# A change to a kernel

A Trainium2 kernel in raw Bass. Each change is traced through the code before it is run; then its result is given, and at the end why.

## The inputs

The reference program's inputs, by name, type and shape:

~~~text
L0_attn_x: float32 [4, 1024, 256]
L0_attn_Wq: float32 [256, 1024]
L0_attn_Wk: float32 [256, 1024]
L0_attn_Wv: float32 [256, 1024]
L0_attn_W_pre_th: float32 [16, 16]
L0_attn_W_post_th: float32 [16, 16]
L0_attn_mem_k: float32 [16, 4, 64]
L0_attn_mem_v: float32 [16, 4, 64]
L0_attn_head_scale_params: float32 [1, 16, 1, 1]
L0_attn_Wg: float32 [256, 1024]
L0_attn_bg: float32 [1024]
L0_attn_Wo: float32 [1024, 256]
L0_ffn_W_fc: float32 [1024, 256]
L0_ffn_ln_w: float32 [1024]
L0_ffn_ln_b: float32 [1024]
L0_ffn_W_proj: float32 [256, 1024]
~~~

## The kernel

This version passes the check below. Parts that the changes do not touch are left out, as marked.

~~~python
import math
import numpy as np
import concourse.bass as bass
import concourse.mybir as mybir
from contextlib import ExitStack
B, N, DIM = 4, 1024, 256
H, DH = 16, 64
MEM, TOPK = 4, 64
HID = 1024
P = 128
DC = DIM // P
FC = HID // P
HP = H // 2
# ... lines 14 to 17 left out
IB = N // P
R8 = P // H
TPB = P // R8
TPH = TPB // 2
JW = MEM + N
# ... lines 23 to 29 left out
DRING = 2
RING = 6
FAST_IB = 2
DAMP = (0.95, 0.65)
SMALL = 2.0 ** -50
# ... lines 35 to 37 left out
def width(ib):
    return MEM + P * (ib + 1)
def pieces(n):
    k = -(-n // 512)
    cuts = [n * i // k for i in range(k + 1)]
    return list(zip(cuts[:-1], cuts[1:]))
# ... lines 44 to 84 left out
def build(nc, x, Wq, Wk, Wv, pre_th, post_th, mem_kT, mem_v, hs_col, Wg, bg_col, Wo, WfcT, lnw_col, lnb_col, WpT,
# ... lines 86 to 96 left out
    with ExitStack() as top:
        def sb(name, shape):
            return top.enter_context(nc.sbuf_tensor(name, shape, F32))
        ps = [top.enter_context(nc.psum_tensor(f"bank{i}", [P, 512], F32)) for i in range(8)]
        ident = sb("ident", [P, P])
        ones = sb("ones", [P, P])
        eps = sb("eps", [P, 1])
        mkT = sb("mkT", [P, HP * MEM])
        with ExitStack() as ctx:
            ffn_w = ctx.enter_context(nc.sbuf_tensor("ffn_w1", [P, FFN_W], F32))
# ... lines 107 to 112 left out
        with ExitStack() as ctx:
            ffn_w = ctx.enter_context(nc.sbuf_tensor("ffn_w2", [P, FFN_W], F32))
# ... lines 115 to 120 left out
def weights_setup(nc, ps, ident, blocks, ones, ffn_w, wd, eps, ident_c, blocks_c, WfcT, WpT, lnw_col, lnb_col):
    Wfc, Wp, Bsum, Csum = ffn_views(ffn_w)
    with ExitStack() as ctx:
# ... lines 124 to 135 left out
        s = semaphores(nc, ctx, "w", dict(load=1, asum=1, ones=1, tot=1, link=1, wp=1, sums=1, done=1, kept=1))
# ... lines 137 to 157 left out
        def _(pe):
            pe.wait_ge(s["ones"], 1)
            pe.wait_ge(s["asum"], 2)
            nc.tensor.matmul(ps[0][:, 0:2], ones[:], asum[:], start=True, stop=True).then_inc(s["tot"], 1)
# ... lines 162 to 164 left out
            for c in range(FC):
                last = nc.tensor.matmul(ps[2][:, 0:DIM], ones[:], wb[:, c, :], start=(c == 0), stop=(c == FC - 1))
            last.then_inc(s["sums"], 1)
        @block.vector
        def _(dve):
# ... lines 170 to 176 left out
            nc.vector.memset(ones[:], 1.0).then_inc(s["ones"], 1)
# ... lines 178 to 188 left out
            for c in range(FC):
                nc.vector.tensor_scalar(wb[:, c, :], tern[:, c * DIM:(c + 1) * DIM], lnb[:, c:c + 1], None, ALU.mult)
                last = nc.vector.tensor_scalar(Wp[:, c, 0:DIM], tern[:, c * DIM:(c + 1) * DIM], lnw[:, c:c + 1], None,
                                               ALU.mult)
            last.then_inc(s["wp"], 2)
            dve.wait_ge(s["sums"], 1)
            nc.vector.tensor_copy(Bsum, ps[1][:, 0:DIM]).then_inc(s["done"], 1)
            nc.vector.tensor_copy(Csum, ps[2][:, 0:DIM]).then_inc(s["done"], 1)
def token_stage(nc, consts, tag, src, dst, qkv=None, wd=None):
    ps, ident, ones, ffn_w, eps = consts
    Wfc, Wp, Bsum, Csum = ffn_views(ffn_w)
    with ExitStack() as ctx:
# ... lines 201 to 271 left out
        def _(pe):
# ... lines 273 to 278 left out
            with pe.Fori(0, B) as b:
                for u in range(U):
                    n = u
                    def turn(k):
                        pe.wait_ge(s["xn"], (n * LNS + k + 1) * TT)
                        for c in range(DC):
                            for t in range(TT):
                                last = nc.tensor.transpose(ps[c][:, t * P:(t + 1) * P],
                                                           xn[:, t, c * P:(c + 1) * P], ident[:])
                        last.then_inc(s["tr"], 1)
                        pe.wait_ge(s["xnT"], (n * LNS + k + 1) * DC)
                    turn(0)
                    for h in range(FC):
                        if h >= 2:
                            pe.wait_ge(s["gelu"], n * FC + h - 1)
                        for c in range(DC):
                            last = nc.tensor.matmul(ps[2 + h % 2][:], Wfc[:, c, h * P:(h + 1) * P], xnT[:, c, :],
                                                    start=(c == 0), stop=(c == DC - 1))
                        last.then_inc(s["hid"], 1)
                    pe.wait_ge(s["gelu"], (n + 1) * FC)
                    pe.wait_ge(s["sq"], (n + 1) * FC)
                    for t in range(TT):
                        for h in range(FC):
                            nc.tensor.matmul(ps[4 + t][:, 0:DIM + 1], gT[:, h, t * P:(t + 1) * P], Wp[:, h, :],
                                             start=(h == 0), stop=(h == FC - 1))
                        for h in range(FC):
                            last = nc.tensor.matmul(ps[4 + t][:, DIM + 1:DIM + 2], g2T[:, h, t * P:(t + 1) * P],
                                                    ones[:, 0:1], start=(h == 0), stop=(h == FC - 1))
                        last.then_inc(s["out"], 1)
# ... lines 308 to 310 left out
                    for c in range(QC + 1):
                        if c < QC:
                            if c >= 2:
                                pe.wait_ge(s["qk"], n * QC + c - 1)
                            for k in range(DC):
                                last = nc.tensor.matmul(ps[c % 2][:],
                                                        W4[:, c // HP, k, (c % HP) * P:(c % HP + 1) * P],
                                                        xnT[:, k, :], start=(k == 0), stop=(k == DC - 1))
                            last.then_inc(s["proj"], 1)
# ... lines 320 to 325 left out
                    for c in range(HP):
                        if c >= 2:
                            pe.wait_ge(s["sig"], n * HP + c - 1)
                        for k in range(DC):
                            last = nc.tensor.matmul(ps[4 + c % 2][:], W4[:, 3, k, c * P:(c + 1) * P], xnT[:, k, :],
                                                    start=(k == 0), stop=(k == DC - 1))
                        last.then_inc(s["gate"], 1)
                    for c in range(VC):
# ... lines 334 to 336 left out
                        for k in range(DC):
                            last = nc.tensor.matmul(ps[6 + c % 2][:], xnT[:, k, t * P:(t + 1) * P],
                                                    W4[:, 2, k, h * 512:(h + 1) * 512], start=(k == 0),
                                                    stop=(k == DC - 1))
                        last.then_inc(s["val"], 1)
# ... lines 342 to 344 left out
        def _(act):
            if qkv:
                act.wait_ge(s["w_in"], 112)
                nc.scalar.activation(msq[:], mraw[:], ACT.Square).then_inc(s["memk"], 1)
                act.wait_ge(s["memk"], 2)
                nc.scalar.activation(mrt[:], ps[3][:, 0:HP * MEM], ACT.Sqrt).then_inc(s["memk"], 1)
            with act.Fori(0, B) as b:
                for u in range(U):
                    n = u
                    def norm(k):
# ... lines 355 to 358 left out
                        for c in range(DC):
                            nc.scalar.activation(xnT[:, c, :], ps[c][:], ACT.Copy).then_inc(s["xnT"], 1)
# ... lines 361 to 365 left out
                    nc.scalar.activation(f["hstd"][:], f["nv"][:], ACT.Sqrt, bias=eps[:, 0:1],
                                         scale=-1.0).then_inc(s["hstd"], 1)
# ... lines 368 to 370 left out
                    for c in range(QC + 1):
                        if c < QC:
# ... lines 373 to 375 left out
                            nc.scalar.activation(sq[:, c % 2, :], ps[c % 2][:], ACT.Square).then_inc(s["square"], 1)
# ... lines 377 to 390 left out
        def _(pool):
            with pool.Fori(0, B) as b:
                for u in range(U):
                    n = u
                    for h in range(FC):
                        pool.wait_ge(s["gelu"], n * FC + h + 1)
                        nc.gpsimd.tensor_tensor(g2T[:, h, :], gT[:, h, :], gT[:, h, :], ALU.mult).then_inc(s["sq"], 1)
                    if not qkv:
                        continue
                    for c in range(HP):
# ... lines 401 to 403 left out
                        nc.gpsimd.tensor_scalar(gs[:, c % 2, :], sg[:, c % 2, :], hs[:, c:c + 1], None,
                                                ALU.mult).then_inc(s["gs"], 1)
# ... lines 406 to 409 left out
        def _(dve):
# ... lines 411 to 417 left out
            if qkv:
# ... lines 419 to 423 left out
                nc.vector.tensor_tensor(mkT[:], mraw[:], msq[:], ALU.mult)
            with dve.Fori(0, B) as b:
                for u in range(U):
                    n = u
                    def norm(k):
# ... lines 429 to 434 left out
                        for t in range(TT):
                            nc.vector.tensor_scalar(xn[:, t, :], X[:, u, t, :], f["mv"][:, t, 0:1],
                                                    f["rstd"][:, t:t + 1], ALU.subtract, ALU.mult).then_inc(s["xn"], 1)
                    dve.wait_ge(s["x_in"][u], 16)
                    norm(0)
                    for t in range(TT):
                        dve.wait_ge(s["out"], n * TT + t + 1)
                        link(nc.vector.tensor_scalar(f["st"][:, t, :], ps[4 + t][:, DIM:DIM + 2], 1.0 / HID, None,
                                                     ALU.mult))
                    link(nc.vector.tensor_scalar(f["nmu"][:], f["st"][:, :, 0], -1.0, None, ALU.mult))
                    link(nc.vector.tensor_tensor(f["nv"][:], f["st"][:, :, 0], f["st"][:, :, 0], ALU.mult))
                    nc.vector.tensor_tensor(f["nv"][:], f["nv"][:], f["st"][:, :, 1],
                                            ALU.subtract).then_inc(s["hstat"], 1)
                    dve.wait_ge(s["hstd"], n + 1)
                    link(nc.vector.reciprocal(f["hrstd"][:], f["hstd"][:]))
                    for t in range(TT):
                        link(nc.vector.scalar_tensor_tensor(out=f["t1"][:, t], in0=Bsum, scalar=f["nmu"][:, t:t + 1],
                                                            in1=ps[4 + t][:, 0:DIM], op0=ALU.mult, op1=ALU.add))
                        link(nc.vector.scalar_tensor_tensor(out=f["t2"][:, t], in0=f["t1"][:, t],
                                                            scalar=f["hrstd"][:, t:t + 1], in1=Csum,
                                                            op0=ALU.mult, op1=ALU.add))
                        nc.vector.scalar_tensor_tensor(out=X[:, u, t], in0=f["t2"][:, t], scalar=0.5,
                                                       in1=X[:, u, t], op0=ALU.mult, op1=ALU.add).then_inc(s["res"], 1)
                    dve.wait_ge(s["res"], (n + 1) * TT)
                    if qkv:
                        norm(1)
                        for c in range(QC):
# ... lines 462 to 466 left out
                            nc.vector.scalar_tensor_tensor(out=qn[:, c % 2, :], in0=ps[c % 2][:],
                                                           scalar=QK_SCALE if c < HP else 1.0, in1=ri[:, c % 2, :],
                                                           op0=ALU.mult, op1=ALU.mult).then_inc(s["qk"], 1)
# ... lines 470 to 476 left out
                        dve.wait_ge(s["v_st"][0], 16 * (n + 1) * (VC // 2))
                        dve.wait_ge(s["v_st"][1], 16 * (n + 1) * (VC // 2))
                end_round(s, dve, b)
def attention(nc, ps, mkT, ones, qd, kd, gd, vd, x1d, x2d, sd, pre_th, post_th, mem_v, Wo_d, delta_c, mask_c,
              guess_c):
    S = IB * TPB
    MPC = [len(pieces(width(s // TPB))) for s in range(S)]
# ... lines 484 to 489 stand in the diff
    FAST = FAST_IB * TPB
    SQ = [(i - FAST + 1 if i >= FAST and k == 0 else 0) for i in range(S) for k in range(MPC[i])]
    TWO = IB // 2 - 1
    ATO = [(TWO + 1) * (hb % 2) if hb // 2 < TWO else 0 for hb in range(2 * IB)]
    with ExitStack() as ctx:
        def sb(name, shape, dt=F32):
            return ctx.enter_context(nc.sbuf_tensor(name, shape, dt))
        kT = sb("kT", [P, HP, JW])
        V = sb("V", [P, IB, INNER])
# ... lines 499 to 501 left out
        Sn = sb("Sn", [P, SNR, JW])
        Sg = sb("Sg", [P, DRING, JW])
        D = sb("D", [P, RING, JW])
        SG = sb("SG", [P, 2, JW])
        W = sb("W", [P, 2, JW])
        junk = sb("junk", [P, JW], mybir.dt.bfloat16)
        E = sb("E", [P, 2, JW])
        AT = sb("AT", [P, IB + 1, H, P // 2])
        UT = sb("UT", [P, HP, P])
        Wo = sb("Wo", [P, HP, DIM])
        x1 = sb("x1", [P, 2, DIM])
        x2 = sb("x2", [P, 2, DIM])
        delta = sb("delta", [P, P])
        wrep = sb("wrep", [P, 2, H])
        kpre = sb("kpre", [P, H, R8])
        kpost = sb("kpost", [P, H, R8])
        kr = sb("kr", [P, 2, H * R8])
        mask = sb("mask", [P, 2 * P - R8])
        top8 = sb("top8", [P, TOPK])
        guess = sb("guess", [P, 2, IB * TPB])
        iota8 = sb("iota8", [P, 8])
        half = sb("half", [P, 1])
        rmax = sb("rmax", [P, RING])
        nmax = sb("nmax", [P, RING])
        sums = sb("sums", [P, RING, 2])
        mom = sb("mom", [P, 6])
        slope = sb("slope", [P, RING])
        nt = sb("nt", [P, RING, 3])
        cnt = sb("cnt", [P, RING, 3])
        upd = sb("upd", [P, 2])
        w = sb("w", [P, RING, 5])
        m8 = sb("m8", [P, RING, 8])
        pick = sb("pick", [P, RING])
        vk = sb("vk", [P, RING])
        bad = sb("bad", [P, RING, 4])
        flag = sb("flag", [1, 2], mybir.dt.int32)
        rs = sb("rs", [P, 2])
        ri = sb("rinv", [P, 2])
        s = semaphores(nc, ctx, "t", dict(c_in=1, kpre=1, konst=1, k_in=IB, v_in=IB, q_in=2, g_in=1, mem_k=1, s_ps=1, s_sb=1,
                                    s_st=SNR, sg_in=DRING, mixed=1, d_raw=1, d_ok=1, rmax=1, nm=1, exp=1, sums=1, nt0=1, nt1=1, nt2=1,
                                    cnt1=1, cnt2=1, cnt3=1, prep=1, v=1, pick=1, vk=1, bad=1, any=1, flag=1, prob=1,
                                    link=1, general=1, chain=1,
                                    rinv=1, kr=1, post=1, at=1, av=1, ut=1, y=1, x_in=2, x_ok=1,
# ... lines 545 to 547 left out
        def _(sp):
# ... lines 549 to 551 left out
            sp.dma_start(Wo[:], Wo_d.rearrange("(c p) n -> p c n", p=P)).then_inc(s["c_in"], 16)
            sp.dma_start(vm[:], mem_v).then_inc(s["c_in"], 16)
            for i, th in enumerate((pre_th, post_th)):
                for g in range(H):
                    sp.dma_start(wrep[g * R8:(g + 1) * R8, i, :],
                                 th[g:g + 1, :].broadcast_to([R8, H])).then_inc(s["c_in"], 16)
            with sp.Fori(0, B) as b:
                def keys(ib):
                    r = slice(ib * P, (ib + 1) * P)
                    sp.dma_start(kT[:, :, MEM + ib * P:MEM + (ib + 1) * P], kd[b, :, :, r]).then_inc(s["k_in"][ib], 16)
                    if ib >= 2:
                        sp.wait_ge(s["s_ps"], HCUM[H * (ib - 1)])
                    sp.dma_start(qT[:, ib % 2], qd[b, :, :, r]).then_inc(s["q_in"][ib % 2], 16)
                def late(ib):
# ... lines 566 to 570 left out
                    if ib >= 2:
                        sp.wait_ge(s["x_ok"], ib - 1)
                    sp.dma_start(x1[:, ib % 2], x1d[b, r, :]).then_inc(s["x_in"][ib % 2], 16)
                def store(ib, h):
                    k = ib * H + h
                    n = width(ib)
                    sp.wait_ge(s["s_sb"], HCUM[k + 1])
                    sp.dma_start(sd[ib % 2, h, :, 0:n], Sn[:, k % SNR, 0:n]).then_inc(s["s_st"][k % SNR], 16)
                def load(i):
                    ib, t = i // TPB, i % TPB
                    n = width(ib)
                    if t == 0:
                        for v in range(SNR):
                            sp.wait_ge(s["s_st"][v], 16 * (H * (ib + 1) // SNR))
# ... lines 585 to 587 left out
                                 sd[ib % 2, :, t * R8:(t + 1) * R8, 0:n]).then_inc(s["sg_in"][i % DRING], 16)
                keys(0)
                for h in range(H):
                    store(0, h)
                keys(1)
                late(0)
                for i in range(DRING):
# ... lines 595 to 603 stand in the diff
                        sp.wait_ge(s["x_ok"], ib)
                        sp.dma_start(x2d[b, (ib - 1) * P:ib * P, :],
                                     x2[:, (ib - 1) % 2]).then_inc(s["x_st"][(ib - 1) % 2], 16)
                    if t == 8 and ib + 2 < IB:
                        keys(ib + 2)
                    if t == 8 and ib >= 1:
                        late(ib)
                sp.wait_ge(s["x_ok"], IB)
                sp.dma_start(x2d[b, (IB - 1) * P:IB * P, :],
                             x2[:, (IB - 1) % 2]).then_inc(s["x_st"][(IB - 1) % 2], 16)
                for v in range(2):
                    sp.wait_ge(s["x_st"][v], 16 * IB // 2)
                end_round(s, sp, b, leader=True)
        @block.tensor
        def _(pe):
            pe.wait_ge(s["c_in"], 16 * (5 + 2 * H))
            pe.wait_ge(s["kpre"], 2)
            with pe.Fori(0, B) as b:
                def scores(ib, h):
                    k = ib * H + h
                    if h == 0:
                        pe.wait_ge(s["k_in"][ib], 16)
                        if ib == 0:
                            pe.wait_ge(s["mem_k"], 1)
                        pe.wait_ge(s["q_in"][ib % 2], 16 * (ib // 2 + 1))
                    lo = DH * (h % 2)
                    for i, (c0, c1) in enumerate(pieces(width(ib))):
                        m = HCUM[k] + i
                        if m >= 2:
                            pe.wait_ge(s["s_sb"], m - 1)
                        nc.tensor.matmul(ps[m % 2][:, 0:c1 - c0], qT[lo:lo + DH, ib % 2, h // 2, :],
                                         kT[lo:lo + DH, h // 2, c0:c1], start=True, stop=True).then_inc(s["s_ps"], 1)
                def mix(i, rest):
                    if not rest:
                        pe.wait_ge(s["sg_in"][i % DRING], 16 * (i // DRING + 1))
                    for k, (c0, c1) in enumerate(pieces(width(i // TPB))):
                        if (k >= 2) != rest:
                            continue
                        m = MCUM[i] + k
                        if m >= 2:
                            pe.wait_ge(s["d_raw"], m - 1)
                        if m >= 2 and SQ[m - 2] > 0:
                            pe.wait_ge(s["sums"], SQ[m - 2])
                        nc.tensor.matmul(ps[2 + m % 2][:, 0:c1 - c0], kpre[:].rearrange("p h r -> p (h r)"),
                                         Sg[:, i % DRING, c0:c1], start=True, stop=True).then_inc(s["mixed"], 1)
                def post(i):
                    ib = i // TPB
                    pe.wait_ge(s["prob"], i + 1)
# ... lines 652 to 660 stand in the diff
                        else:
                            for c in range(4 * (g - 1), min(4 * g, ib + 1)):
                                last = nc.tensor.matmul(bank[:, (c % 4) * P:(c % 4 + 1) * P],
# ... lines 664 to 677 stand in the diff
                    pe.wait_ge(s["at"], PCUM[(hb + 1) * TPH])
                    if hb % 2 == 0:
# ... lines 680 to 685 stand in the diff
                        for c in range(ib + 1):
                            nc.tensor.matmul(dst, V[:, c, h * DH:(h + 1) * DH], AT[:, c + ATO[hb], h, :],
                                             start=(c == 0), stop=False)
                        last = nc.tensor.matmul(dst, vm[:, h * DH:(h + 1) * DH], AT[0:MEM, ATO[hb] + ib + 1, h, :], start=False,
                                                stop=True)
# ... lines 691 to 735 stand in the diff
                    for k, (c0, c1) in enumerate(pieces(width(i // TPB))):
                        m = MCUM[i] + k
                        act.wait_ge(s["mixed"], m + 1)
                        src, dst = ps[2 + m % 2][:, 0:c1 - c0], D[:, i % RING, c0:c1]
                        if i >= FAST and k == 0:
                            nc.scalar.activation(dst, src, ACT.Identity,
                                                 accum_out=sums[:, i % RING, 0:1]).then_inc(s["d_raw"], 1)
                            if i == FAST + 1:
                                act.wait_ge(s["sums"], 1)
                            elif i == FAST + 2:
# ... lines 746 to 752 stand in the diff
                def count(i, r):
                    n, o = width(i // TPB), i - FAST
                    act.wait_ge(s[f"nt{r}"], o + 1)
                    if r == 0:
                        act.wait_ge(s["d_ok"], i + 1)
                        act.wait_ge(s["sums"], min(o + 2, S - FAST))
                    if r == 1:
                        act.wait_ge(s["cnt1"], min(o + 2, S - FAST))
                    if r == 2 and o >= 2:
                        act.wait_ge(s["pick"], o - 1)
                    out = SG[:, i % 2, 0:n] if r == 2 else junk[:, 0:n]
                    nc.scalar.activation(out, D[:, i % RING, 0:n], ACT.Sign, bias=nt[:, i % RING, r:r + 1],
                                         accum_out=cnt[:, i % RING, r:r + 1]).then_inc(s[f"cnt{r + 1}"], 1)
                def exps(i):
                    n = width(i // TPB)
                    act.wait_ge(s["nm"], i + 1)
                    if i >= 2:
                        act.wait_ge(s["post"], PCUM[i - 1])
                    nc.scalar.activation(E[:, i % 2, 0:n], D[:, i % RING, 0:n], ACT.Exp,
                                         bias=nmax[:, i % RING:i % RING + 1]).then_inc(s["exp"], 1)
                def turned(i):
                    ib, t, hb = i // TPB, i % TPH, i // TPH
                    need = hb - 1 if ib < TWO else hb
                    if t == 0 and need >= 1:
                        act.wait_ge(s["av"], need)
# ... lines 778 to 784 stand in the diff
                        else:
                            c0, c1 = 4 * (g - 1), min(4 * g, ib + 1)
# ... lines 787 to 811 stand in the diff
            pool.wait_ge(s["c_in"], 16 * (5 + 2 * H))
            for i, k in enumerate((kpre, kpost)):
                for h in range(H):
                    last = nc.gpsimd.tensor_scalar(k[:, h, :], delta[:, 0:R8], wrep[:, i, h:h + 1], None, ALU.mult)
                last.then_inc(s["kpre"], 1)
            nc.gpsimd.memset(half[:], 0.5)
            nc.gpsimd.iota(iota8[:], [[1, 8]], base=0, channel_multiplier=0, allow_small_or_imprecise_dtypes=True).then_inc(s["konst"], 1)
            pool.wait_ge(s["kpre"], 2)
            with pool.Fori(0, B) as b:
# ... lines 821 to 823 left out
                def chain(ins):
                    links[0] += 1
                    ins.then_inc(s["chain"], 1)
                    pool.wait_ge(s["chain"], links[0])
                ts, tt = nc.gpsimd.tensor_scalar, nc.gpsimd.tensor_tensor
                def causal(i):
                    ib, t = i // TPB, i % TPB
                    n = width(ib)
                    pool.wait_ge(s["d_raw"], MCUM[i + 1])
                    d = D[:, i % RING, n - P:n]
                    tt(d, d, mask[:, P - R8 - R8 * t:2 * P - R8 - R8 * t], ALU.add).then_inc(s["d_ok"], 1)
                def first_guess(i):
                    e, n = i % RING, pieces(width(i // TPB))[0][1]
                    pool.wait_ge(s["sums"], i - FAST + 1)
# ... lines 838 to 847 stand in the diff
                       ALU.add).then_inc(s["nt0"], 1)
                def better(i, r):
                    e, n = i % RING, width(i // TPB)
                    pool.wait_ge(s[f"cnt{r}"], i - FAST + 1)
                    if i > FAST:
                        pool.wait_ge(s[f"nt{r}"], i - FAST)
                    chain(ts(upd[:, r - 1:r], cnt[:, e, r - 1:r], float(n - 2 * TOPK + 1), slope[:, e:e + 1], ALU.add,
                             ALU.mult))
                    ts(nt[:, e, r:r + 1], upd[:, r - 1:r], DAMP[r - 1], nt[:, e, r - 1:r], ALU.mult,
                       ALU.add).then_inc(s[f"nt{r}"], 1)
                def prepare(i):
                    e, n = i % RING, width(i // TPB)
                    o = i - FAST
                    pool.wait_ge(s["cnt3"], o + 1)
                    pool.wait_ge(s["prob"], i - 1)
                    chain(ts(w[:, e, 0:1], cnt[:, e, 2:3], float(n - 2 * TOPK + 1), None, ALU.add))
                    chain(ts(w[:, e, 1:2], w[:, e, 0:1], 0.0, -2.0, ALU.is_gt, ALU.mult))
                    chain(ts(w[:, e, 2:3], w[:, e, 1:2], 1.0, None, ALU.add))
                    chain(ts(w[:, e, 3:4], w[:, e, 2:3], SMALL, None, ALU.mult))
                    ts(W[:, i % 2, 0:n], D[:, i % RING, 0:n], w[:, e, 2:3], SMALL, ALU.mult, ALU.mult).then_inc(s["v"], 1)
                    chain(tt(bad[:, e, 3:4], w[:, e, 0:1], w[:, e, 2:3], ALU.mult))
                    ts(w[:, e, 4:5], bad[:, e, 3:4], -0.5, -0.5, ALU.mult, ALU.add).then_inc(s["prep"], 1)
# ... lines 870 to 907 stand in the diff
        @block.vector
        def _(dve):
            dve.wait_ge(s["konst"], 1)
            with dve.Fori(0, B) as b:
                links = [0]
                def link(ins):
# ... lines 914 to 923 stand in the diff
                    link(nc.vector.scalar_tensor_tensor(out=W[:, h, 0:n], in0=SG[:, h, 0:n], scalar=w[:, e, 2:3],
                                                        in1=W[:, h, 0:n], op0=ALU.is_equal, op1=ALU.subtract,
                                                        reverse1=True))
                    link(nc.vector.max(m8[:, e, :], W[:, h, 0:n]))
                    dve.wait_ge(s["prep"], o + 1)
# ... lines 929 to 934 stand in the diff
                    nc.vector.sem_clear(s["general"])
                    count = [0]
                    def step(ins):
                        count[0] += 1
                        ins.then_inc(s["general"], 1)
                        dve.wait_ge(s["general"], count[0])
                    for r in range(TOPK // 8):
                        t8 = top8[:, 8 * r:8 * r + 8]
                        step(nc.vector.max(t8, d if r == 0 else rest))
                        if r < TOPK // 8 - 1:
                            step(nc.vector.match_replace(out=rest, in_to_replace=t8, in_values=d if r == 0 else rest,
                                                         imm_value=NEG))
                    step(nc.vector.tensor_copy(vk[:, e:e + 1], top8[:, TOPK - 1:TOPK]))
                def threshold(i):
                    if i < FAST:
# ... lines 950 to 956 stand in the diff
                    with dve.If(missed > 0):
                        general(i)
                def select(i):
                    e, n = i % 2, width(i // TPB)
                    dve.wait_ge(s["exp"], i + 1)
                    if i >= 2:
                        dve.wait_ge(s["kr"], i - 1)
                    nc.vector.scalar_tensor_tensor(out=E[:, e, 0:n], in0=D[:, i % RING, 0:n], scalar=vk[:, i % RING:i % RING + 1],
                                                   in1=E[:, e, 0:n], op0=ALU.is_ge, op1=ALU.mult,
                                                   accum_out=rs[:, e:e + 1]).then_inc(s["prob"], 1)
                    dve.wait_ge(s["prob"], i + 1)
                    nc.vector.reciprocal(ri[:, e:e + 1], rs[:, e:e + 1]).then_inc(s["rinv"], 1)
                def gated(hb):
                    ib = hb // 2
                    dve.wait_ge(s["av"], hb + 1)
                    if hb % 2 == 0:
                        dve.wait_ge(s["g_in"], 16 * (ib + 1))
                        if ib >= 1:
                            dve.wait_ge(s["y"], ib)
                    o = (hb % 2) * (P // 2)
                    nc.vector.tensor_tensor(UT[:, :, o:o + P // 2], ps[6][:].rearrange("p (c r) -> p c r", c=HP),
                                            gT[:, :, o:o + P // 2], ALU.mult).then_inc(s["ut"], 1)
                def residual(ib):
                    dve.wait_ge(s["y"], ib + 1)
# ... lines 981 to 1000 stand in the diff
    for tile in range(FAST_IB * TPB, IB * TPB):
        for r in range(R8):
            keys = MEM + tile * R8 + r + 1
            lo, hi = -8.0, 8.0
            while hi - lo > 1e-9:
                mid = (lo + hi) / 2
                if 0.5 * math.erfc(mid / math.sqrt(2)) * keys > TOPK - 0.5:
# ... lines 1008 to 1010 left out
            density = math.exp(-lo * lo / 2) / math.sqrt(2 * math.pi)
# ... lines 1012 to 1014 left out
def kernel(L0_attn_x, L0_attn_Wq, L0_attn_Wk, L0_attn_Wv, L0_attn_W_pre_th, L0_attn_W_post_th, L0_attn_mem_k,
# ... lines 1016 to 1021 left out
    head = np.asarray(L0_attn_head_scale_params).reshape(H, 1)
    p = np.arange(P)
    u = np.arange(2 * P - R8)
    layout = dict(
# ... lines 1026 to 1030 left out
        hs_col=pair_cols(np.broadcast_to(head, (H, DH)).reshape(-1)),
        Wg=np.asarray(L0_attn_Wg), bg_col=pair_cols(L0_attn_bg), Wo=np.asarray(L0_attn_Wo),
# ... lines 1033 to 1046 left out
    out = nc.dram_tensor("out_x", (B, N, DIM), F32, kind="ExternalOutput").ap()
# ... lines 1048 to 1050 left out
~~~

## The check

Each version is built for the chip and then run in the instruction-level simulator with its race detector on. The run must end, and the outputs must be finite and agree with the reference within bounds. A version can fail by a data race, a semaphore race, a deadlock, NaN or inf, wrong values, a read of memory that it has not written, or a refusal by the build. The simulator fills memory that was never written with NaN and refuses most reads of bytes that still belong to an earlier tile. The race detector takes semaphore waits and drains, with what follows from them, as order. Queue order serves between TensorE's matmuls and transposes, except in the row-tile case below; on another engine it does not order a compute instruction's write after an earlier compute instruction's read, whatever the distance. It also counts as data races, when nothing orders them, two engines on one PSUM bank and 32-partition quadrant, reads included; two matmuls from different row tiles of one tiling mode into one bank and quadrant; and two Pool instructions in which different Q7 cores both read or both write the same 16 partitions, the cores being counted from each operand's start partition. A wait on an engine's compute instruction covers its earlier compute instructions. Most reads of SBUF or PSUM bytes last written under another tensor's name are refused, padding included.

## Change 1, to the kernel above

~~~diff
--- before.py
+++ after.py
@@ -484,6 +484,8 @@
     MCUM = [sum(MPC[:s]) for s in range(S + 1)]
     HPC = [len(pieces(width(k // H))) for k in range(IB * H)]
     HCUM = [sum(HPC[:k]) for k in range(IB * H + 1)]
+    HSTEPS = 12
+    HEADS = [range(H * t // HSTEPS, H * (t + 1) // HSTEPS) if t < HSTEPS else range(0) for t in range(TPB)]
     PG = [-(-(s // TPB + 1) // 4) + 1 for s in range(S)]
     PCUM = [sum(PG[:s]) for s in range(S + 1)]
     SNR = 2
@@ -595,9 +597,9 @@
                     load(i)
                 for i in range(S):
                     ib, t = i // TPB, i % TPB
-                    if t < H // 2 and ib + 1 < IB:
-                        store(ib + 1, 2 * t)
-                        store(ib + 1, 2 * t + 1)
+                    if ib + 1 < IB:
+                        for h in HEADS[t]:
+                            store(ib + 1, h)
                     if i + DRING < S:
                         load(i + DRING)
                     if t == 10 and ib >= 1:
@@ -652,9 +654,10 @@
                     pe.wait_ge(s["kr"], i + 1)
                     for g in range(PG[i]):
                         m = PCUM[i] + g
-                        if m >= 2:
-                            pe.wait_ge(s["at"], m - 1)
-                        bank = ps[4 + m % 2]
+                        free = bank_free(i, g)
+                        if free > 0:
+                            pe.wait_ge(s["at"], free)
+                        bank = ps[7 if g == 0 else 4 + g % 2]
                         if g == 0:
                             last = nc.tensor.matmul(bank[0:MEM, 0:P], E[:, i % 2, 0:MEM], kr[:, i % 2, :],
                                                     start=True, stop=True)
@@ -664,14 +667,18 @@
                                                         E[:, i % 2, MEM + c * P:MEM + (c + 1) * P],
                                                         kr[:, i % 2, :], start=True, stop=True)
                         last.then_inc(s["post"], 1)
+                def bank_free(i, g):
+                    for j in range(i, -1, -1):
+                        for f in reversed(range(PG[j])):
+                            if (j < i or f < g) and (f == g == 0 or (f * g > 0 and f % 2 == g % 2)):
+                                return PCUM[j] + f + 1
+                    return 0
                 def any_bad(i):
                     n = i - FAST
                     pe.wait_ge(s["bad"], n + 1)
                     if n >= 1:
                         pe.wait_ge(s["flag"], n)
-                    if i >= 19:
-                        pe.wait_ge(s["x_ok"], (i - 19) // TPB + 1)
-                    nc.tensor.matmul(ps[7][0:1, 511:512], bad[:, i % RING, 0:1], ones[:, 0:1], start=True,
+                    nc.tensor.matmul(ps[7][64:65, 0:1], bad[:, i % RING, 0:1], ones[:, 0:1], start=True,
                                      stop=True).then_inc(s["any"], 1)
                 def values(hb):
                     ib = hb // 2
@@ -680,6 +687,8 @@
                         pe.wait_ge(s["v_in"][ib], 16)
                     if hb >= 1:
                         pe.wait_ge(s["ut"], hb)
+                    if hb % 2 == 0 and hb >= 2:
+                        pe.wait_ge(s["x_ok"], ib)
                     for h in range(H):
                         lo = DH * (h % 2)
                         dst = ps[6][lo:lo + DH, (h // 2) * DH:(h // 2 + 1) * DH]
@@ -691,45 +700,36 @@
                     last.then_inc(s["av"], 1)
                 def project(ib):
                     pe.wait_ge(s["ut"], 2 * (ib + 1))
-                    if ib >= 1:
-                        pe.wait_ge(s["x_ok"], ib)
                     for p in range(HP):
-                        last = nc.tensor.matmul(ps[7][:, 0:DIM], UT[:, p, :], Wo[:, p, :], start=(p == 0),
+                        last = nc.tensor.matmul(ps[6][:, 0:DIM], UT[:, p, :], Wo[:, p, :], start=(p == 0),
                                                 stop=(p == HP - 1))
                     last.then_inc(s["y"], 1)
                 for h in range(H):
                     scores(0, h)
                 mix(0, False)
-                for k in range(S + 7):
+                for k in range(S + 9):
                     ib, t = k // TPB, k % TPB
+                    heads = HEADS[t] if ib + 1 < IB else range(0)
+                    if k < S:
+                        mix(k, True)
+                    for h in heads[:1]:
+                        scores(ib + 1, h)
+                    if k + 1 < S:
+                        mix(k + 1, False)
+                    for h in heads[1:]:
+                        scores(ib + 1, h)
+                    if 5 <= k < S + 5:
+                        post(k - 5)
                     if FAST + 4 <= k < S + 4:
                         any_bad(k - 4)
-                    if k < S:
-                        mix(k, True)
-                    if k + 1 < S:
-                        mix(k + 1, False)
-                    if t < H // 2 and ib + 1 < IB:
-                        scores(ib + 1, 2 * t)
-                        scores(ib + 1, 2 * t + 1)
-                    if k >= 12 and (k - 12) % TPH == 0:
-                        values((k - 12) // TPH)
-                    if 4 <= k < S + 4:
-                        post(k - 4)
-                    if k >= 22 and (k - 22) % TPB == 0:
-                        project((k - 22) // TPB)
+                    if k >= 13 and (k - 13) % TPH == 0:
+                        values((k - 13) // TPH)
+                    if k >= 24 and (k - 24) % TPB == 0:
+                        project((k - 24) // TPB)
                 end_round(s, pe, b)
         @block.scalar
         def _(act):
             with act.Fori(0, B) as b:
-                def scores(ib, h):
-                    k = ib * H + h
-                    if k >= SNR:
-                        act.wait_ge(s["s_st"][k % SNR], 16 * (k // SNR))
-                    for i, (c0, c1) in enumerate(pieces(width(ib))):
-                        m = HCUM[k] + i
-                        act.wait_ge(s["s_ps"], m + 1)
-                        nc.scalar.activation(Sn[:, k % SNR, c0:c1], ps[m % 2][:, 0:c1 - c0],
-                                             ACT.Copy).then_inc(s["s_sb"], 1)
                 def mixed(i):
                     if i >= RING:
                         act.wait_ge(s["prob"], i - RING + 1)
@@ -746,7 +746,7 @@
                                 act.wait_ge(s["cnt1"], 1)
                             elif i >= FAST + 3:
                                 act.wait_ge(s["cnt2"], i - 3 - FAST + 1)
-                            nc.scalar.activation(junk[:, 0:c1 - c0], src, ACT.Square,
+                            nc.scalar.activation(junk[:, 0:c1 - c0], src, ACT.Square, scale=1.0 / math.sqrt(c1 - c0),
                                                  accum_out=sums[:, i % RING, 1:2]).then_inc(s["sums"], 1)
                         else:
                             nc.scalar.activation(dst, src, ACT.Copy).then_inc(s["d_raw"], 1)
@@ -778,7 +778,7 @@
                     for g in range(PG[i]):
                         m = PCUM[i] + g
                         act.wait_ge(s["post"], m + 1)
-                        bank = ps[4 + m % 2]
+                        bank = ps[7 if g == 0 else 4 + g % 2]
                         if g == 0:
                             dst = AT[0:MEM, ATO[hb] + ib + 1, :, t * R8:(t + 1) * R8]
                             src = bank[0:MEM, 0:P].rearrange("p (h r) -> p h r", h=H)
@@ -787,25 +787,19 @@
                             dst = AT[:, c0 + ATO[hb]:c1 + ATO[hb], :, t * R8:(t + 1) * R8]
                             src = bank[:, 0:(c1 - c0) * P].rearrange("p (c h r) -> p c h r", h=H, r=R8)
                         nc.scalar.activation(dst, src, ACT.Copy).then_inc(s["at"], 1)
-                for h in range(H):
-                    scores(0, h)
-                for k in range(S + 4):
-                    ib, t = k // TPB, k % TPB
+                for k in range(S + 6):
                     if FAST + 3 <= k < S + 3:
                         count(k - 3, 2)
                     if k < S:
                         mixed(k)
-                    if t < H // 2 and ib + 1 < IB:
-                        scores(ib + 1, 2 * t)
-                        scores(ib + 1, 2 * t + 1)
+                    if k >= 6:
+                        turned(k - 6)
                     if FAST + 1 <= k < S + 1:
                         count(k - 1, 0)
                     if FAST + 2 <= k < S + 2:
                         count(k - 2, 1)
-                    if 3 <= k < S + 3:
-                        exps(k - 3)
-                    if k >= 4:
-                        turned(k - 4)
+                    if 4 <= k < S + 4:
+                        exps(k - 4)
                 end_round(s, act, b)
         @block.gpsimd
         def _(pool):
@@ -838,10 +832,9 @@
                     if i > FAST:
                         pool.wait_ge(s["nt0"], i - FAST)
                     chain(ts(mom[:, 0:1], sums[:, e, 0:1], -1.0 / n, None, ALU.mult))
-                    chain(ts(mom[:, 1:2], sums[:, e, 1:2], 1.0 / n, None, ALU.mult))
-                    chain(tt(mom[:, 2:3], mom[:, 0:1], mom[:, 0:1], ALU.mult))
-                    chain(tt(mom[:, 3:4], mom[:, 1:2], mom[:, 2:3], ALU.subtract))
-                    chain(ts(mom[:, 5:6], mom[:, 3:4], 0.0, None, ALU.max))
+                    chain(ts(mom[:, 3:4], mom[:, 0:1], mom[:, 0:1], sums[:, e, 1:2], ALU.mult,
+                             ALU.subtract))
+                    chain(ts(mom[:, 5:6], mom[:, 3:4], -1.0, 0.0, ALU.mult, ALU.max))
                     chain(tt(mom[:, 4:5], mom[:, 5:6], half[:], ALU.pow))
                     chain(ts(slope[:, e:e + 1], mom[:, 4:5], guess[:, 1, i:i + 1], None, ALU.mult))
                     ts(nt[:, e, 0:1], mom[:, 4:5], guess[:, 0, i:i + 1], mom[:, 0:1], ALU.mult,
@@ -870,38 +863,29 @@
                 def judge(i):
                     e, o = i % RING, i - FAST
                     pool.wait_ge(s["pick"], o + 1)
-                    chain(tt(bad[:, e, 2:3], nt[:, e, 2:3], w[:, e, 3:4], ALU.mult))
-                    chain(tt(bad[:, e, 1:2], m8[:, e, 0:1], bad[:, e, 2:3], ALU.add))
-                    chain(ts(bad[:, e, 2:3], bad[:, e, 1:2], 0.0, None, ALU.is_equal))
-                    chain(ts(bad[:, e, 1:2], bad[:, e, 3:4], -15.5, None, ALU.is_lt))
-                    tt(bad[:, e, 0:1], bad[:, e, 1:2], bad[:, e, 2:3], ALU.add).then_inc(s["bad"], 1)
-                    ts(vk[:, e:e + 1], pick[:, e:e + 1], w[:, e, 2:3], 1.0 / SMALL, ALU.mult,
-                       ALU.mult).then_inc(s["vk"], 1)
-                def negate_max(i):
-                    pool.wait_ge(s["rmax"], i + 1)
-                    e = i % RING
-                    ts(nmax[:, e:e + 1], rmax[:, e:e + 1], -1.0, None, ALU.mult).then_inc(s["nm"], 1)
+                    chain(ts(bad[:, e, 2:3], nt[:, e, 2:3], w[:, e, 3:4], m8[:, e, 0:1], ALU.mult, ALU.add))
+                    chain(ts(bad[:, e, 1:2], bad[:, e, 2:3], 0.0, None, ALU.is_equal))
+                    ts(bad[:, e, 0:1], bad[:, e, 3:4], -15.5, bad[:, e, 1:2], ALU.is_lt,
+                       ALU.add).then_inc(s["bad"], 1)
                 def spread(i):
                     pool.wait_ge(s["rinv"], i + 1)
                     if i >= 2:
                         pool.wait_ge(s["post"], PCUM[i - 1])
                     ts(kr[:, i % 2, :], kpost[:].rearrange("p h r -> p (h r)"), ri[:, i % 2:i % 2 + 1], 1.0,
                        ALU.mult, ALU.mult).then_inc(s["kr"], 1)
-                for k in range(S + 4):
+                for k in range(S + 5):
+                    if k < S:
+                        causal(k)
                     if FAST + 3 <= k < S + 3:
                         prepare(k - 3)
-                    if k < S:
-                        causal(k)
-                    if 4 <= k:
-                        spread(k - 4)
+                    if k >= 5:
+                        spread(k - 5)
                     if FAST <= k < S:
                         first_guess(k)
                     if FAST + 1 <= k < S + 1:
                         better(k - 1, 1)
                     if FAST + 2 <= k < S + 2:
                         better(k - 2, 2)
-                    if 2 <= k < S + 2:
-                        negate_max(k - 2)
                     if FAST + 3 <= k < S + 3:
                         judge(k - 3)
                 end_round(s, pool, b)
@@ -914,10 +898,21 @@
                     links[0] += 1
                     ins.then_inc(s["link"], 1)
                     dve.wait_ge(s["link"], links[0])
+                def scores(ib, h):
+                    k = ib * H + h
+                    if k >= SNR:
+                        dve.wait_ge(s["s_st"][k % SNR], 16 * (k // SNR))
+                    for i, (c0, c1) in enumerate(pieces(width(ib))):
+                        m = HCUM[k] + i
+                        dve.wait_ge(s["s_ps"], m + 1)
+                        nc.vector.tensor_copy(Sn[:, k % SNR, c0:c1], ps[m % 2][:, 0:c1 - c0]).then_inc(s["s_sb"], 1)
                 def row_max(i):
                     dve.wait_ge(s["d_ok"], i + 1)
                     nc.vector.tensor_reduce(rmax[:, i % RING:i % RING + 1], D[:, i % RING, 0:width(i // TPB)],
                                             mybir.AxisListType.X, ALU.max).then_inc(s["rmax"], 1)
+                    dve.wait_ge(s["rmax"], i + 1)
+                    nc.vector.tensor_scalar(nmax[:, i % RING:i % RING + 1], rmax[:, i % RING:i % RING + 1], -1.0,
+                                            None, ALU.mult).then_inc(s["nm"], 1)
                 def search(i):
                     e, h, n, o = i % RING, i % 2, width(i // TPB), i - FAST
                     dve.wait_ge(s["v"], o + 1)
@@ -929,6 +924,9 @@
                     nc.vector.scalar_tensor_tensor(out=top8[:, 0:8], in0=iota8[:], scalar=w[:, e, 4:5],
                                                    in1=m8[:, e, :], op0=ALU.is_equal, op1=ALU.mult,
                                                    accum_out=pick[:, e:e + 1]).then_inc(s["pick"], 1)
+                    dve.wait_ge(s["pick"], o + 1)
+                    nc.vector.tensor_scalar(vk[:, e:e + 1], pick[:, e:e + 1], w[:, e, 2:3], 1.0 / SMALL, ALU.mult,
+                                            ALU.mult).then_inc(s["vk"], 1)
                 def general(i):
                     e, n = i % RING, width(i // TPB)
                     d, rest = D[:, e, 0:n], W[:, i % 2, 0:n]
@@ -950,7 +948,7 @@
                         general(i)
                         return
                     dve.wait_ge(s["any"], i - FAST + 1)
-                    nc.vector.tensor_copy(flag[0:1, i % 2:i % 2 + 1], ps[7][0:1, 511:512]).then_inc(s["flag"], 1)
+                    nc.vector.tensor_copy(flag[0:1, i % 2:i % 2 + 1], ps[7][64:65, 0:1]).then_inc(s["flag"], 1)
                     dve.wait_ge(s["flag"], i - FAST + 1)
                     missed = dve.value_load(flag[0:1, i % 2:i % 2 + 1], min_val=0, max_val=2 * P)
                     dve.wait_ge(s["vk"], i - FAST + 1)
@@ -981,20 +979,28 @@
                     dve.wait_ge(s["x_in"][ib % 2], 16 * (ib // 2 + 1))
                     if ib >= 2:
                         dve.wait_ge(s["x_st"][ib % 2], 16 * (ib // 2))
-                    nc.vector.tensor_tensor(x2[:, ib % 2, :], ps[7][:, 0:DIM], x1[:, ib % 2, :],
+                    nc.vector.tensor_tensor(x2[:, ib % 2, :], ps[6][:, 0:DIM], x1[:, ib % 2, :],
                                             ALU.add).then_inc(s["x_ok"], 1)
-                for k in range(S + 8):
-                    if k >= 23 and (k - 23) % TPB == 0:
-                        residual((k - 23) // TPB)
-                    if 4 <= k < S + 4:
-                        threshold(k - 4)
-                        select(k - 4)
+                for h in range(H):
+                    scores(0, h)
+                for k in range(S + 9):
+                    ib, t = k // TPB, k % TPB
+                    heads = HEADS[t] if ib + 1 < IB else range(0)
+                    if 5 <= k < S + 5:
+                        threshold(k - 5)
+                        select(k - 5)
+                    for h in heads[:1]:
+                        scores(ib + 1, h)
                     if 1 <= k < S + 1:
                         row_max(k - 1)
+                    for h in heads[1:]:
+                        scores(ib + 1, h)
                     if FAST + 3 <= k < S + 3:
                         search(k - 3)
-                    if k >= 13 and (k - 13) % TPH == 0:
-                        gated((k - 13) // TPH)
+                    if k >= 14 and (k - 14) % TPH == 0:
+                        gated((k - 14) // TPH)
+                    if k >= 24 and (k - 24) % TPB == 0:
+                        residual((k - 24) // TPB)
                 end_round(s, dve, b)
 def guess_table():
     table = np.zeros((P, 2, IB * TPB), np.float32)
~~~

### Trace

1. Hunks in order.
- HSTEPS/HEADS spread 16 heads over 12 steps.
- SP stores follow HEADS.
- `post` uses banks 7 (g=0), 5 (g=1) and 4 (g=2), with `bank_free`.
- `any_bad` moves to `ps[7][64:65, 0:1]`.
- `values` gains an `x_ok` wait; `project` moves to `ps[6]`.
- The PE loop is reordered and runs S+9 steps.
- ACT loses `scores`, scales Square, takes the new post banks and runs S+6 steps.
- Pool: shorter `first_guess` and `judge`; `vk` and `negate_max` go; a new order over S+5 steps.
- DVE gains `scores`, `nmax` and `vk`, reads `ps[6]` in `residual`, and runs S+9 steps.

2. Constants: IB=8, TPB=16, TPH=8, S=128, FAST=32. Widths run from 132 to 1028, so 1 to 3 pieces. PG is 2 for ib 0-3 and 3 for ib 4-7. HEADS[0]=[0], HEADS[1]=[1], HEADS[2]=[2,3], ..., HEADS[11]=[14,15]. Every head appears once, in the same order on SP, PE and DVE. `load(16(ib+1))` is issued at t=14, after the last store at t=11, so its `s_st` total is reachable.

3. `scores` on DVE. PE waits `s_sb >= m-1` before reusing bank m%2; DVE waits `s_ps >= m+1` and increments `s_sb` per piece. The even/odd heads use row tiles 0 and 64, but two writes to one bank have the DVE copy between them. Sn slot k%2 waits `s_st >= 16*(k//2)`, that is store(k-2) landed. Could store(ib+1,0) overwrite `sd` still being read by load(16ib-1)? PE waited that load's `sg_in` for mix(16ib-1) before the scores matmul of step 16ib, whose `s_ps` leads through `s_sb` to SP. Ordered. A PSUM fp32 input to `tensor_copy` on DVE is legal.

4. Post banks. `bank_free(i,g)` scans back for the last (j,f) with both zero, or both non-zero with equal parity, and returns PCUM[j]+f+1. For i=1,g=0: (0,0) gives 1. For i=64 (ib=4), g=2: no earlier f=2 exists, so it returns 0, and ps[4] has no other user in the stage. For i=65,g=2: PCUM[64]+3. ACT's `turned` reads with the same bank formula. Each write therefore follows the ACT read of that bank.

5. Bank 7 now holds g=0 output on partitions 0-3 and the flag at partition 64. Is this a bank collision between PE/ACT in one place and DVE/PE in another? The Trainium skill on PSUM puts the conflict, and the zero region of a starting matmul, at bank by 32-partition quadrant; 0-31 and 64-95 differ. Both matmuls contract 128 rows, so there are no different row tiles. The next `any_bad` waits `flag >= n`, after DVE's read. Start 64 is a legal column position for M=1, and the DVE copy goes from start 64 to 0, both quadrant starts. Closed.

6. Bank 6 sharing. values(hb) runs at step 13+8hb, project(ib) at 24+16ib, gated(hb) at 14+8hb, residual(ib) at 24+16ib. For ib=0: values 13 and 21, gated 14 and 22, project and residual 24, values(2) at 29.
- project waits `ut >= 2`, so both gated reads are finished.
- values(2) waits `x_ok >= 1`, so residual(0) has read.
- values(3) waits `ut >= 3`.
- gated(2) waits `y >= 1` before overwriting UT.
The last ones are values(15) at 133, gated(15) at 134, project(7) and residual(7) at 136, inside 0..136.

7. `nmax` on DVE. tensor_reduce increments `rmax`, DVE waits `rmax >= i+1`, then writes nmax and increments `nm`. Is the WAR against exps(i-6) covered? row_max(i) is at step i+1 after select(i-4), which waited `exp >= i-3`. The rmax slot's former reader is covered by the same chain, since exps(i-6) waited `nm`. Closed.

8. `vk` on DVE. It waits `pick >= o+1`, then reads pick and w[2]. w[2] came from Pool before `prep`, which search waits on. The old reader of the vk slot, select(i-6), is behind `dve.wait_ge(s["prob"], i + 1)`. pick's former reader is behind the `vk` wait in `threshold`. Pool's rewrite of w in prepare(i+6) waits `prob >= i+5`. general's overwrite of vk follows the `vk` wait. All ordered.

9. Pool arithmetic. In `judge`, (nt*w3)+m8, then is_equal 0, then (bad3 < -15.5)+bad1: the same logic as before, and w3 is plus or minus a power of two, so its product is exact. In `first_guess`, mom3 = mean² - sums1, where Square now scales by 1/sqrt(c1-c0), so sums1 is the mean square; n is the first piece, equal to c1-c0. mom5 = max(-mom3, 0), the variance. No unwritten column is read: mom[1], mom[2] and bad's old uses are gone. Two pointer scalars, or an immediate with a pointer, are forms this Pool code uses in the final nt0 line and in `better`; all are fp32, [P,1], in SBUF. Each dependent step keeps `chain`.

10. Rings with the later select. mixed(i) waits `prob >= i-5`, so select(i-6), at DVE step i-1, frees D. Pool's reads of D reach DVE through `v`; ACT's through `cnt3`, `v` and `exp`. W: prepare(i) waits `prob >= i-1`, so general(i-2) and search(i-2) are finished. E: exps(i) waits post(i-2). kr and ri: select(i) waits spread(i-2); spread(i) waits post(i-2). SG: count(i,2) waits `pick >= o-1`. junk: count(k-1,0), count(k-2,1) and mixed(k) keep their mutual order and their waits on `sums`, `cnt1` and `cnt2`. Nothing is short by a slot.

11. Deadlock, a middle step k=70. PE: mix(70,True), head scores, mix(71,False), post(65), any_bad(66).
- The head needs DVE copies after select(65): exp(65) is ACT step 69, any(65) is PE step 69, kr for select(65) is spread(63) at Pool 68. All earlier.
- mix(71,False) needs mixed(70) at ACT step 70, which waits `prob >= 65`, select(64), DVE step 69. ACT first runs count(67,2): nt2 from Pool step 69.
- post(65) needs prob 66 (DVE start of 70), and spread(65), in Pool step 70 after causal(70) and prepare(67). These need mixed(70), cnt3(67) at ACT 70, and prob >= 66. No backward edge.
- Its bank needs turned(64), ACT step 70, fed by post(64) at PE step 69.
- any_bad(66): judge(66) at Pool 69, and flag from threshold(65), DVE 70.
- search(67) at DVE 70 needs prepare(67), Pool 70. Closed.

12. Deadlock at block edges. turned(8hb), ACT step 8hb+6, needs at most av hb, values(hb-1) at PE step 8hb+5; that needs turned(8hb-1) at ACT 8hb+5. Forward only. SP at t=10 waits `x_ok >= ib`, DVE step 16ib+8; SP has already issued load(16ib+12) and the stores up to t=10, so DVE can reach it. keys(ib+2) waits scores of block ib, finished a block earlier. The waits in `late` are left out; the printed `x_ok >= ib-1` is met early.

13. Ends: post(127) at 132, turned(127) at 133, spread(127) at 132, exps(127) at 131, any_bad(127) at 131; all ranges cover them. `end_round` is left out; the semaphore set is unchanged.

14. Weighing: no fault was found. The riskiest access is `project` writing `ps[6]`, which `values` shares; `pe.wait_ge(s["ut"], 2 * (ib + 1))` and the new `x_ok` wait close it. The flag in bank 7 rests on quadrant separation. A pass is forecast, with the residual risk in the unseen waits.

Verdict before the run: it passes the check (chance of passing: 85 in 100).

### Result

The version passed the check.

## Why change 1 passed

A near version deadlocked:

~~~text
DeadlockException: Deadlock detected!
simulate(): machine quiescent with 17 timeline(s) still parked — deadlock:
  Core 0: PE waits for ACT, ACT waits for PE.
  The program has branches, so an instruction said to be still to come may never run.
  Core 0: PE is stuck at I-3771 (Matmult, kernel.py:684): t_at0 (Sem209) is 96 and must be >= 97. ACT I-7134 (Activation, kernel.py:792) adds 1 on each pass of its loop, and 
~~~

From that version to this one:

~~~diff
--- before.py
+++ after.py
@@ -660,6 +660,4 @@
                         bank = ps[7 if g == 0 else 4 + g % 2]
                         if g == 0:
-                            if i > FAST:
-                                pe.wait_ge(s["flag"], i - FAST)
                             last = nc.tensor.matmul(bank[0:MEM, 0:P], E[:, i % 2, 0:MEM], kr[:, i % 2, :],
                                                     start=True, stop=True)
@@ -681,6 +679,5 @@
                     if n >= 1:
                         pe.wait_ge(s["flag"], n)
-                    pe.wait_ge(s["at"], PCUM[i - 1] + 1)
-                    nc.tensor.matmul(ps[7][0:1, 511:512], bad[:, i % RING, 0:1], ones[:, 0:1], start=True,
+                    nc.tensor.matmul(ps[7][64:65, 0:1], bad[:, i % RING, 0:1], ones[:, 0:1], start=True,
                                      stop=True).then_inc(s["any"], 1)
                 def values(hb):
@@ -952,5 +949,5 @@
                         return
                     dve.wait_ge(s["any"], i - FAST + 1)
-                    nc.vector.tensor_copy(flag[0:1, i % 2:i % 2 + 1], ps[7][0:1, 511:512]).then_inc(s["flag"], 1)
+                    nc.vector.tensor_copy(flag[0:1, i % 2:i % 2 + 1], ps[7][64:65, 0:1]).then_inc(s["flag"], 1)
                     dve.wait_ge(s["flag"], i - FAST + 1)
                     missed = dve.value_load(flag[0:1, i % 2:i % 2 + 1], min_val=0, max_val=2 * P)
~~~

The place most easily broken is bank 7, which now holds both the g=0 post output (partitions 0-3) and the flag.

The near version kept the flag at `ps[7][0:1, 511:512]`, in the same quadrant as that output. It therefore ordered the two with `pe.wait_ge(s["at"], PCUM[i - 1] + 1)` in `any_bad`, and with a `flag` wait in `post`.

The `at` wait closed a cycle. The stuck value, at least 97 with `at` at 96, is PCUM[48]+1, and kernel.py:684 is the flag matmul, so this is `any_bad(49)` in PE step 53. The 97th `at` comes from `turned(48)`. There ib=3 is no longer below TWO=3, so `need` is 6 and ACT waits `av` for `values(5)`. PE issues `values(5)` in step 53 too, but after `any_bad`. For earlier tiles `need` was hb-1, so the wait was met.

The passing version moves the flag to `ps[7][64:65, 0:1]`. The PSUM page states the deciding rule: collisions and zero regions go by bank and 32-partition quadrant, so both waits can go. `post(49)` still needs `at` 97, but in step 54, after `values(5)`. The cycle follows from the code and the message. The near version without its waits was not run.

The trace in hindsight. The forecast was right. Step 5 decided it: quadrants 0-31 and 64-95 differ, so the flag needs no order against the post output. Step 12 supplied the matching edge: `turned(8hb)` needs `values(hb-1)` at PE step 8hb+5, the edge on which the near version closed its cycle. On recount, one detail of step 11 is too strict: at step 70 the head is head 8 with two pieces, whose `s_sb` waits need only head 7's copies, made in DVE step 69 after `select(64)`, not copies after `select(65)`. The need is met earlier than stated, so the step's conclusion stands; Steps 12 and 13 leaned on left-out lines, for the waits in `late` and for `end_round`. The pass settles both doubts for this simulator run, as well as the two-scalar Pool forms of step 9. It says nothing of a chip run, which was not run.

To carry over. When two results share a PSUM bank, check whether different 32-partition quadrants make an ordering wait needless. If a wait is added instead, follow its producer back and see whether it needs something the waiting engine issues later, at the first tile where a wait formula changes.
